# A change to a kernel

A Trainium2 kernel in raw Bass for eight cores. Each change is traced through the code before it is run; then its result is given, and at the end why.

## The reference

~~~python
import numpy as np
import jax
import jax.numpy as jnp
def _softmax(x, axis=-1):
    return jax.nn.softmax(x, axis=axis)
def _gelu(x):
    return jax.nn.gelu(x, approximate=True)
def _silu(x):
    return jax.nn.silu(x)
def _sigmoid(x):
    return jax.nn.sigmoid(x)
def _layernorm(x, axis=-1, eps=1e-5):
    m = jnp.mean(x, axis=axis, keepdims=True)
    v = jnp.var(x, axis=axis, keepdims=True)
    return (x - m) / jnp.sqrt(v + eps)
def _scatter_add(tgt, idx, src, axis=0):
    return tgt.at[idx].add(src)
def _segment_sum(src, seg, n):
    return jax.ops.segment_sum(src, seg, n)
kernel_name = 'mk_sandwich_d1_jaxref_1024_01be95'
def setup_inputs(seed: int = 0):
    np.random.seed(seed)
    _w = jnp.asarray
    def _L0_attn_setup():
        import jax, jax.numpy as jnp
        import numpy as np
        key = jax.random.key(seed)
        k1, k2, k3 = jax.random.split(key, 3)
        N, S, D = (8, 2048, 1024)
        x = jax.random.normal(k1, (N, S, D), dtype=jnp.float32)
        std = np.sqrt(2.0 / D).astype(np.float32)
        w_lhs = jax.random.normal(k2, (1, 1, D), dtype=jnp.float32) * std
        w_rhs = jax.random.normal(k3, (1, 1, D), dtype=jnp.float32) * std
        return {'x': x, 'w_lhs': w_lhs, 'w_rhs': w_rhs}
    _L0_attn_in = _L0_attn_setup()
    def _L0_ffn_setup():
        import jax, jax.numpy as jnp
        import numpy as np
        N_EXPERTS = 8
        TOP_K = 2
        D_MODEL = 1024
        HIDDEN = 4096
        ROUTED_H = 1024
        BATCH, SEQ = (2, 4096)
        key = jax.random.key(seed)
        ks = jax.random.split(key, 8)
        std = 0.02
        return {'x': jax.random.normal(ks[0], (BATCH, SEQ, D_MODEL), dtype=jnp.float32), 'w12': std * jax.random.normal(ks[1], (N_EXPERTS, 2 * ROUTED_H, D_MODEL), dtype=jnp.float32), 'w3': std * jax.random.normal(ks[2], (N_EXPERTS, D_MODEL, ROUTED_H), dtype=jnp.float32), 'shared_w1': std * jax.random.normal(ks[3], (HIDDEN, D_MODEL), dtype=jnp.float32), 'shared_w2': std * jax.random.normal(ks[4], (HIDDEN, D_MODEL), dtype=jnp.float32), 'shared_w3': std * jax.random.normal(ks[5], (D_MODEL, HIDDEN), dtype=jnp.float32), 'router_w': std * jax.random.normal(ks[6], (N_EXPERTS, D_MODEL), dtype=jnp.float32), 'expert_bias': jnp.zeros((N_EXPERTS,), dtype=jnp.float32)}
    _L0_ffn_in = _L0_ffn_setup()
    _d = {
        "L0_attn_x": _L0_attn_in["x"],
        "L0_attn_w_lhs": _L0_attn_in["w_lhs"],
        "L0_attn_w_rhs": _L0_attn_in["w_rhs"],
        "L0_ffn_w12": _L0_ffn_in["w12"],
        "L0_ffn_w3": _L0_ffn_in["w3"],
        "L0_ffn_shared_w1": _L0_ffn_in["shared_w1"],
        "L0_ffn_shared_w2": _L0_ffn_in["shared_w2"],
        "L0_ffn_shared_w3": _L0_ffn_in["shared_w3"],
        "L0_ffn_router_w": _L0_ffn_in["router_w"],
        "L0_ffn_expert_bias": _L0_ffn_in["expert_bias"],
    }
    _x0 = _d["L0_attn_x"]
    _d["L0_attn_x"] = jax.random.normal(jax.random.fold_in(jax.random.key(seed), 1), (8, 2048, 1024), dtype=_x0.dtype)
    del _x0
    return _d
def reference(L0_attn_x, L0_attn_w_lhs, L0_attn_w_rhs, L0_ffn_w12, L0_ffn_w3, L0_ffn_shared_w1, L0_ffn_shared_w2, L0_ffn_shared_w3, L0_ffn_router_w, L0_ffn_expert_bias):
    def _L0_attn_ref(x, w_lhs, w_rhs):
        import jax, jax.numpy as jnp
        import numpy as np
        lhs = x * w_lhs
        rhs = x * w_rhs
        scores = jnp.einsum('nsd,ntd->nst', lhs, rhs)
        attn = jax.nn.softmax(scores, axis=2)
        return jnp.einsum('nst,ntd->nsd', attn, x)
    def _L0_ffn_ref(x, w12, w3, shared_w1, shared_w2, shared_w3, router_w, expert_bias):
        import jax, jax.numpy as jnp
        import numpy as np
        N_EXPERTS = 8
        TOP_K = 2
        D_MODEL = 1024
        HIDDEN = 4096
        ROUTED_H = 1024
        BATCH, SEQ = (2, 4096)
        b, s, d = x.shape
        xf = x.reshape(-1, d)
        shared = jax.nn.silu(xf @ shared_w1.T) * (xf @ shared_w2.T) @ shared_w3.T
        scores = jax.nn.sigmoid(xf @ router_w.T)
        _, top_idx = jax.lax.top_k(scores + expert_bias, TOP_K)
        mask = jax.nn.one_hot(top_idx, N_EXPERTS, dtype=xf.dtype).sum(axis=-2)
        gates = scores * mask
        h12 = jnp.einsum('td,ehd->teh', xf, w12)
        h1, h2 = jnp.split(h12, 2, axis=-1)
        h = jax.nn.silu(h1) * h2 * gates[:, :, None]
        routed = jnp.einsum('teh,edh->td', h, w3)
        return (shared + routed).reshape(b, s, d)
    x = L0_attn_x
    x = x + _layernorm(_L0_attn_ref(_layernorm(x, axis=-1), L0_attn_w_lhs, L0_attn_w_rhs), axis=-1)
    x = x + _layernorm(_L0_ffn_ref(_layernorm(x, axis=-1), L0_ffn_w12, L0_ffn_w3, L0_ffn_shared_w1, L0_ffn_shared_w2, L0_ffn_shared_w3, L0_ffn_router_w, L0_ffn_expert_bias), axis=-1)
    return x
~~~

## The kernel

This version passes the check below. Parts that the changes do not touch are left out, as marked.

~~~python
import numpy as np
import concourse.bass as bass
import concourse.mybir as mybir
from concourse.bass_utils import run_bass_kernel_spmd
F32 = mybir.dt.float32
BF16 = mybir.dt.bfloat16
I32 = mybir.dt.int32
U32 = mybir.dt.uint32
AX = mybir.AxisListType.X
ALU = mybir.AluOpType
ACT = mybir.ActivationFunctionType
P = 128
D = 1024
NCD = D // P
H_SH = 4096
NEXP = 8
RH = 1024
EPS = 1e-5
# ... lines 19 to 27 stand in the diff
NR = 4
NCST = 2 * NR * NEXP + NB + NEXP
def _act_table_idx(nc, set_name):
    from concourse.hw_specs import get_activation_tables
    for idx, name in enumerate(get_activation_tables(nc.m.arch).keys()):
        if name == set_name:
            return idx
    raise KeyError(set_name)
def build_program():
# ... lines 37 to 56 stand in the diff
        fb = int(np.prod(shape[1:])) * mybir.dt.size(dtype)
        assert 0 <= off and off + fb <= ARENA_B, (name, off)
        return nc.alloc_sbuf_tensor_at(name, shape, dtype, offset=SB_BASE + off)
    a_fm = sb_at("afm", [P, NCD, T], BF16, 0)
    n1_fm = sb_at("n1fm", [P, NCD, T], BF16, 32 * KB)
    n1_tm = [sb_at(f"n1tm{i}", [P, D], BF16, (68 + 2 * i) * KB) for i in range(NT)]
    P_T = [sb_at(f"pt{b}", [P, NT, QB], BF16, (100 + 16 * b) * KB) for b in range(NQB)]
# ... lines 64 to 77 stand in the diff
    s_w12 = [[s_all[b][n - 2][:, 0:2 * n, :].rearrange("p (n k) (c q) -> p n k c q", k=2, q=P)
              for n in (2, 3)] for b in range(2)]
    s_w3 = [[s_all[b][n - 2][:, 2 * n:3 * n, :] for n in (2, 3)] for b in range(2)]
    e_all = [sb_at(f"eall_{h}", [P, 12, KB], BF16, e_off[h]) for h in range(2)]
# ... lines 82 to 100 stand in the diff
        fb = int(np.prod(shape[1:])) * mybir.dt.size(dtype)
        pp += (fb + 63) // 64 * 64
        return t
    wlv = sb_seq("wlv", [P, NCD], F32)
    wrv = sb_seq("wrv", [P, NCD], F32)
    wprod = sb_seq("wprod", [P, NCD], F32)
    tinyv = sb_seq("tinyv", [P, 1], F32)
# ... lines 108 to 115 stand in the diff
    ltri = sb_seq("ltri", [P, P], BF16)
    rwt_sb = sb_seq("rwt", [P, NCD, NEXP], BF16)
    RC = NR * NEXP
    csts = sb_seq("csts", [P, NCST], F32)
    biasr, iotaE, thr, base0 = (csts[:, 0:RC], csts[:, RC:2 * RC], csts[:, 2 * RC:2 * RC + NB],
                                csts[:, 2 * RC + NB:NCST])
    sc, vsc, mx8, ixf, E1, E2, tmp, prod = (
        sb_seq(n, [P, RC], F32) for n in ("sc", "vsc", "mx8", "ixf", "E1", "E2", "tmp", "prod"))
    ix8 = sb_seq("ix8", [P, RC], U32)
    M = sb_seq("M", [P, RC], BF16)
    base, cnt8, nb8, inc8, st8, one8, delta = (
        sb_seq(n, [P, NEXP], F32) for n in ("base", "cnt8", "nb8", "inc8", "st8", "one8", "delta"))
    slot = [sb_seq(f"slot{k}", [P, NT], F32) for k in range(2)]
# ... lines 129 to 135 stand in the diff
    shift = sb_seq("shift", [P, NT], F32)
    mvy, mv2 = (sb_seq(n, [P, 2 * NT], F32) for n in ("mvy", "mv2"))
    vey, ry, d2y, ve2, r2, nm2, den = (
# ... lines 139 to 145 stand in the diff
        def alloc(self, name, shape, dtype=F32):
            g = nc.psum_tensor(name, shape, dtype)
            h = g.__enter__()
            self.gs.append(g)
# ... lines 150 to 164 left out
    tp2 = phC.alloc("tp2", [P, NCD, P], BF16)
    phC.close()
    phD = Ps()
    hp = [[phD.alloc(f"h{k}p{b}", [P, 512], F32) for k in (1, 2)] for b in "ab"]
    ob = [phD.alloc(f"ob{i}", [P, 512], F32) for i in range(4)]
# ... lines 170 to 177 left out
    def mksem(name):
        g = nc.semaphore(name)
        h = g.__enter__()
        sem_guards.append(g)
# ... lines 182 to 188 stand in the diff
    names += [f"sct{i}" for i in range(len(n2tm))]
    S = {n: mksem(n) for n in names}
    cnt = {n: 0 for n in names}
    _sem_name = {id(S[n]): n for n in names}
    def inc(s, n=1):
        cnt[_sem_name[id(s)]] += n
        return cnt[_sem_name[id(s)]]
    def cur(s):
        return cnt[_sem_name[id(s)]]
    ops = {"sync": [], "gpsimd": [], "tensor": [], "scalar": [], "vector": []}
    def E(eng, fn, drain=False):
        ops[eng].append((fn, drain))
    def W(eng, s, v):
        E(eng, lambda e, s=s, v=v: e.wait_ge(s, v))
    def dma(eng, out_ap, in_ap, s):
        v = inc(s, 16)
        E(eng, lambda e, o=out_ap, i=in_ap, ss=s: e.dma_start(out=o, in_=i).then_inc(ss, 16))
# ... lines 206 to 220 left out
    def wt(eng, tok):
        if tok is None:
            return
        if tok[0] == "dec":
            E(eng, lambda e: e.wait_ge(S[tok[1]], tok[2]).then_inc(S[tok[1]], -tok[2]))
        elif tok[0] == "peek":
            W(eng, S[tok[1]], tok[2])
        elif waited.get((eng, tok[0]), 0) < tok[1]:
            waited[(eng, tok[0])] = tok[1]
            W(eng, S[tok[0]], tok[1])
    def put(eng, fn, sem, drain=False):
        v = inc(S[sem])
        E(eng, lambda e: fn(e).then_inc(S[sem], 1), drain)
        return (sem, v)
    def give(eng, fn, sem):
        E(eng, lambda e: fn(e).then_inc(S[sem], 1))
    def credit(eng, sem, n=1):
        E(eng, lambda e: e.sem_inc(S[sem], n))
    def mm(out, lhsT, rhs, start, stop):
# ... lines 240 to 253 stand in the diff
                we_d[2 * k + h, :, 4 * q * KB:(4 * q + 4) * KB].rearrange("p (a b) -> p a b", b=KB),
# ... lines 255 to 260 stand in the diff
    x_free, x_tok = {}, {}
    def x_load(n, buf):
        wt("sync", x_free.get(buf))
        x_tok[n] = load("sync", x_r[buf][:], x_tiled[n % NT], f"xl{buf}")
# ... lines 265 to 273 left out
    for t_, o_ in ((idnb[:], cst_d[:, P:2 * P]), (onesb[:], cst_d[:, 0:P]), (ltri[:], cst_d[:, 2 * P:3 * P]),
                   (rwt_sb[:].rearrange("p c e -> p (c e)"), rwt_d[:, :])):
        cg_tok = load("gpsimd", t_, o_, "s_cg")
    E("vector", lambda e: e.memset(mhalf[:], -0.5))
    E("vector", lambda e: e.memset(tinyv[:], 1e-30))
    E("vector", lambda e: e.memset(zrow[:], 0.0))
    z_tok = put("vector", lambda e: e.memset(zf[:], 0.0), "dve")
    wt("gpsimd", z_tok)
    wt("scalar", z_tok)
    wt("tensor", cg_tok)
    def moments(src, i, mv_):
        b = i % 2
        V(lambda e: e.bn_stats(bns[b][:, 0:6], src[:, 0:512]), False)
        V(lambda e: e.bn_stats(bns[b][:, 6:12], src[:, 512:1024]))
        V(lambda e: e.bn_aggr(mv_[:, 2 * i:2 * i + 2], bns[b][:]))
# ... lines 289 to 339 left out
    def ln1_bound(i):
# ... lines 341 to 353 left out
        row = lnb[blk % 2]
        brow_free[blk] = put("scalar", lambda e: e.activation(
            row[:], brow[blk % 2][:], ACT.Ln, bias=tinyv[0:1, :]), "act", drain=True)
# ... lines 357 to 380 left out
    for s in range(NT + 3):
# ... lines 382 to 397 left out
        for _ in range(2):
            if ready:
                scores(*ready.pop(0))
        if s == NT - 1:
# ... lines 402 to 408 stand in the diff
    for g in ready:
        scores(*g)
        exps()
    z_done = ("s_z", cur(S["s_z"]))
# ... lines 413 to 439 left out
    def y2(g):
# ... lines 441 to 451 left out
        t = put("vector", lambda e: e.tensor_scalar(
            ve2[:, s], mv2[:, 2 * g + 1:2 * g + 2], float(EPS), None, ALU.add), "dve")
        r2_tok[g] = rsqrt(g, r2, ve2, t)
        wt("sync", y_free[g])
        x2_tok[g] = load("sync", x2s_tiled[g], x2t[o][:], f"x2{o}")
        if g + 4 < NT:
            x_load(NT + g + 4, g % 4)
    def n2a(g):
        o = g % 2
        s = slice(g, g + 1)
        wt("vector", r2_tok[g])
# ... lines 463 to 480 stand in the diff
                E("tensor", f)
        wt("vector", tp2_tok[g])
        n2_tok[g] = put("vector", lambda e: e.tensor_copy(n2_t[:, :, tile(g)], tp2[:]), "dve")
    def logits(g):
        wt("tensor", n2_tok[g])
        wt("tensor", pos_free.get(g // NR - 1))
        for c in range(NCD):
            f = mm(logit[:, (g % NR) * NEXP:(g % NR + 1) * NEXP], n2_fm[c][:, tile(g)], rwt_sb[:, c, :], c == 0, c == NCD - 1)
            if c == NCD - 1:
# ... lines 490 to 496 stand in the diff
    def over(t, n):
        return t[:].rearrange("p (o e) -> p o e", o=1).to_broadcast([P, n, NEXP])
    def route_a(q):
        wt("scalar", logit_tok[NR * q + NR - 1])
        wt("scalar", idx_tok.get(q - 1))
        t = put("scalar", lambda e: e.activation(sc[:], logit[:, 0:RC], ACT.Sigmoid), "act")
        wt("vector", t)
        wt("vector", c_tok)
        V(lambda e: e.tensor_add(vsc[:], sc[:], biasr))
        for i in range(NR):
            s = slice(i * NEXP, (i + 1) * NEXP)
            E("vector", lambda e, s=s: e.max(mx8[:, s], vsc[:, s]), i == NR - 1)
        for i in range(NR):
            s = slice(i * NEXP, (i + 1) * NEXP)
            E("vector", lambda e, s=s: e.max_index(ix8[:, s], mx8[:, s], vsc[:, s]), i == NR - 1)
        V(lambda e: e.tensor_copy(ixf[:], ix8[:]))
        for k, Ek in enumerate((E1, E2)):
            best = e3(ixf)[:, :, k:k + 1]
# ... lines 515 to 522 stand in the diff
            f = mm(logit[:, RPOS + (i + 1) * NEXP:RPOS + (NR + 1) * NEXP].rearrange("p (i e) -> p i e", e=NEXP),
                   onesb[:], M[:, i * NEXP:(i + 1) * NEXP].rearrange("p (o e) -> p o e", o=1).to_broadcast([P, n, NEXP]),
                   False, i == NR - 1)
            if i == NR - 1:
# ... lines 527 to 537 stand in the diff
        V(lambda e: e.tensor_tensor(
            e3(tmp), logit[:, RPOS:RPOS + RC].rearrange("p (i e) -> p i e", e=NEXP), over(base, NR), ALU.add))
        pos_free[q] = put("vector", lambda e: e.tensor_add(
            base[:], base[:], logit[:, RPOS + RC:RPOS + RC + NEXP]), "dve")
        for k, Ek in enumerate((E1, E2)):
            V(lambda e, Ek=Ek: e.tensor_mul(prod[:], Ek[:], tmp[:]))
# ... lines 544 to 550 stand in the diff
        for k in range(2):
            v = inc(S[f"sct{b}"], 16)
# ... lines 553 to 563 stand in the diff
    for g in range(NT):
        av(g)
# ... lines 566 to 573 stand in the diff
        q, s = divmod(g - 6, NR)
# ... lines 575 to 592 stand in the diff
    pair_free = [y_free[NT - 2], y_free[NT - 1]]
    bank_free = [None] * 4
    grp = [0]
    bank_i = [0]
    banks = [0, 1]
# ... lines 598 to 613 stand in the diff
        w = s_w12[sl][n - 2]
# ... lines 615 to 621 stand in the diff
                    E("tensor", f)
            if k == 0:
# ... lines 624 to 627 left out
                ta = put("scalar", lambda e: e.activation(sg[pr][:], hp[pr][0][:], ACT.Silu), "act")
# ... lines 629 to 631 left out
                if mid is not None:
# ... lines 633 to 636 left out
        tv = put("vector", lambda e: e.tensor_mul(SG[b][j][:], sg[pr][:], hp[pr][1][:]), "dve")
        pair_free[pr] = tv
        last_p1[0] = toks[1]
        if hooks:
# ... lines 641 to 650 stand in the diff
            for h in range(2):
# ... lines 652 to 661 stand in the diff
                wt("vector", t)
# ... lines 663 to 672 stand in the diff
        return t
    regs = {}
    for eng, et in (("tensor", nc.tensor), ("scalar", nc.scalar), ("vector", nc.vector), ("sync", nc.sync)):
        regs[eng] = [nc.alloc_register(et.engine, f"{n}_{eng}") for n in ("blo", "bhi")]
# ... lines 677 to 681 left out
    def loop(eng, body):
# ... lines 683 to 688 left out
        def f(e):
            with e.If_lt(lo, hi):
                with e.Fori(lo, hi) as i:
                    i.min_val, i.max_val = 0, 38
                    reg["i"] = i
                    for fn, dr in inner:
                        fn(e)
                        if dr:
                            e.drain()
# ... lines 698 to 721 left out
    def e_S2():
        wt("tensor", ("dec", "cr_gt", 1))
        wt("tensor", ("dec", "cr_of", 1))
        for h in range(2):
            for j in range(NCD):
                f = mm(ob[h][:], GT[:, j, :], e_w3[j // 4][:, j % 4, h * 512:(h + 1) * 512],
                       j == 0, j == NCD - 1)
                if j == NCD - 1:
                    give("tensor", f, "cr_o")
                else:
                    E("tensor", f)
    def act_h(half):
        wt("scalar", ("dec", f"cr_h1{'ab'[half]}", 1))
        give("scalar", lambda e: e.activation(sg[half][:], hp[half][0][:], ACT.Silu), f"cr_s{'ab'[half]}")
    def act_out():
        wt("scalar", ("dec", "cr_o", 1))
        wt("scalar", ("dec", "cr_ys", 16))
# ... lines 739 to 755 stand in the diff
        for eng in ("tensor", "scalar", "vector"):
            load_regs(eng, gs_i[0:1, k:k + 1], ge_i[0:1, k:k + 1])
            E(eng, lambda e, eng=eng: e.reg_add(regs[eng][0], regs[eng][0], 1))
        wt("tensor", e_loaded[(k, 0)])
        wt("tensor", ("dec", "cr_xT", 1))
        wt("tensor", pair_free[0])
# ... lines 762 to 768 stand in the diff
        wt("tensor", pair_free[1])
# ... lines 770 to 776 stand in the diff
        for b in (BT, 0, 1):
            wt("tensor", bank_free[b])
# ... lines 779 to 789 left out
        def act_turn(i):
            act_h(0)
            act_h(1)
# ... lines 793 to 800 stand in the diff
        loop("vector", dve_turn)
        pair_free[0], pair_free[1] = ("dec", "cr_ha", 1), None
        bank_free[0], bank_free[1] = ("dec", "cr_of", 1), None
        bank_free[BT], bank_free[BX] = None, ("peek", "cr_xT", 1)
# ... lines 805 to 814 left out
    def r_last():
# ... lines 816 to 819 left out
    def r_blocks():
        bank_free[BT] = pos_free[NT // NR - 1]
        bank_free[BX] = n2_tok[NT - 1]
        V(lambda e: e.drain(), False)
# ... lines 824 to 834 left out
        V(lambda e: e.tensor_copy(ge_i[:], inc8[:]))
        state["tab"] = put("vector", lambda e: e.tensor_copy(gs_i[:], st8[:]), "dve", drain=True)
    def r_out():
        V(lambda e: e.scalar_tensor_tensor(delta[:], st8[:], float(P), base0, ALU.mult, ALU.subtract))
        for k in range(2):
            V(lambda e, k=k: e.tensor_tensor(
                e3(rhot), iotaE[:, 0:NEXP].rearrange("p (o e) -> p o e", o=1).to_broadcast([P, NT, NEXP]),
                eF[k][:].rearrange("p (i o) -> p i o", o=1).to_broadcast([P, NT, NEXP]), ALU.is_equal))
            V(lambda e: e.tensor_tensor(e3(rprod), e3(rhot), over(delta, NT), ALU.mult))
# ... lines 844 to 851 stand in the diff
        row, past = (nc.alloc_register(nc.sync.engine, n) for n in ("row", "past"))
# ... lines 853 to 878 stand in the diff
        loop("sync", sp_turn)
    def then(*fs):
        def f():
            for g, a in fs:
# ... lines 883 to 948 stand in the diff
        V(lambda e: e.drain(), False)
        V(lambda e: e.bn_stats(bnst[b][:, 0:6], a[:, 0:512]), False)
        V(lambda e: e.bn_stats(bnst[b][:, 6:12], a[:, 512:1024]))
        V(lambda e: e.bn_aggr(mv[:, 2 * i:2 * i + 2], bnst[b][:]))
        t = put("vector", lambda e: e.tensor_scalar(
            vpe[:, i:i + 1], mv[:, 2 * i + 1:2 * i + 2], float(EPS), None, ALU.add), "dve")
# ... lines 955 to 966 left out
    def final_out(i):
# ... lines 968 to 974 left out
        t = put("scalar", lambda e: e.activation(osb[b][:], acc[i][:], ACT.Identity,
                                                 bias=nmr[:, i:i + 1], scale=rstd[:, i:i + 1]), "act")
        wt("gpsimd", t)
        wt("gpsimd", state[("x2", i)])
        state[("add", i)] = put("gpsimd", lambda e: e.tensor_tensor(
            osb[b][:], osb[b][:], x2r[i % NX2][:], ALU.add), "pool")
        wt("sync", state[("add", i)])
        state[("out", i)] = load("sync", out_tiled[i, :, :], osb[b][:], f"os{b}")
        if i + NX2 < NT:
# ... lines 984 to 994 stand in the diff
                tok = p1(u, tb, j, None if k is None else expert_mid)
                if before_e0:
                    dve_X()
                if k is not None:
# ... lines 999 to 1001 left out
                elif state.get("next_e") is not None:
                    k = state.pop("next_e")
# ... lines 1004 to 1025 stand in the diff
            banks[:] = [0, 1, 2, 3]
        if u < NEXP:
            expert(u, pending)
            pending = None
    pending()
    for i in (NT - 2, NT - 1):
        wt("sync", state[("out", i)])
    with nc.Block() as block:
        def emit(eng, name):
            for f, dr in ops[name]:
                f(eng)
                if dr:
                    eng.drain()
        @block.sync
        def _(eng):
            emit(eng, "sync")
        @block.gpsimd
        def _(eng):
            emit(eng, "gpsimd")
        @block.tensor
        def _(eng):
            emit(eng, "tensor")
        @block.scalar
        def _(eng):
            emit(eng, "scalar")
        @block.vector
        def _(eng):
# ... lines 1053 to 1056 left out
def _tiles(w12, w3, n):
    a = w12.reshape(2, n, P, NCD, P).transpose(4, 1, 0, 3, 2).reshape(P, n * 2 * D)
    b = w3.T.reshape(n, P, D).transpose(1, 0, 2).reshape(P, n * D)
    return np.ascontiguousarray(np.concatenate([a, b], axis=1))
def _prep_inputs(L0_attn_x, L0_attn_w_lhs, L0_attn_w_rhs, L0_ffn_w12, L0_ffn_w3,
                 L0_ffn_shared_w1, L0_ffn_shared_w2, L0_ffn_shared_w3,
                 L0_ffn_router_w, L0_ffn_expert_bias):
    f = lambda a: np.asarray(a, dtype=np.float32)
    x = f(L0_attn_x)
    w1, w2, w3s = f(L0_ffn_shared_w1), f(L0_ffn_shared_w2), f(L0_ffn_shared_w3)
# ... lines 1067 to 1073 stand in the diff
    we = np.empty((2 * NEXP, P, 12 * KB), np.float32)
    for e in range(NEXP):
        for hf in range(2):
            s = slice(hf * 512, (hf + 1) * 512)
            a = np.stack([w12[e, :RH][s], w12[e, RH:][s]]).reshape(2, 512, NCD, P).transpose(3, 0, 2, 1)
            b = w3[e][:, s].T.reshape(4, P, D).transpose(1, 0, 2)
            we[2 * e + hf, :, :8 * KB] = a.reshape(P, 8 * KB)
            we[2 * e + hf, :, 8 * KB:] = b.reshape(P, 4 * KB)
    rwt = np.ascontiguousarray(f(L0_ffn_router_w).reshape(NEXP, NCD, P).transpose(2, 1, 0).reshape(P, NCD * NEXP))
    wl = np.ascontiguousarray(f(L0_attn_w_lhs).reshape(NCD, P).T)
    wr = np.ascontiguousarray(f(L0_attn_w_rhs).reshape(NCD, P).T)
    bias = np.tile(f(L0_ffn_expert_bias).reshape(1, NEXP), (P, NR))
# ... lines 1086 to 1105 left out
~~~

## The check

Each version is built for the chip and then run in the instruction-level simulator with its race detector on. The run must end, and the outputs must be finite and agree with the reference within bounds. A version can fail by a data race, a semaphore race, a deadlock, NaN or inf, wrong values, a read of memory that it has not written, or a refusal by the build. The simulator fills memory that was never written with NaN and refuses most reads of bytes that still belong to an earlier tile.

## Change 1, to the kernel above

~~~diff
--- before.py
+++ after.py
@@ -19,9 +19,11 @@
 KB = 1024
 NT = 16
 T = NT * P
-S_UNITS = [3, 3, 3, 3, 3, 3, 3, 3, 3, 2, 3]
-NSU = len(S_UNITS)
-assert sum(S_UNITS) * P == H_SH
+S_PIECES = [3, 3, 3, 3, 3, 3, 3, 3, 3, 3, 2]
+UNITS = [[(0, 0), (1, 1)]] + [[(u + 1, (u + 1) % 2)] for u in range(1, 8)] + [[(9, 1), (10, 0)]]
+NSU = len(UNITS)
+assert sum(S_PIECES) * P == H_SH
+DG = D + 2 * NEXP
 NB = 16
 XS_BLOCKS = NEXP * NB + 2
 YS_BLOCKS = 40
@@ -37,20 +39,20 @@
     QB = 512
     NQB = T // QB
     QT_PER_B = QB // P
-    nc = bass.Bass("TRN2", target_bir_lowering=False)
+    nc = bass.Bass("TRN2", target_bir_lowering=False, dynamic_dma_scratch_size=8 * KB)
     x_d = nc.dram_tensor("x", [T, D], F32, kind="ExternalInput").ap()
     wl_d = nc.dram_tensor("wl", [P, NCD], F32, kind="ExternalInput").ap()
     wr_d = nc.dram_tensor("wr", [P, NCD], F32, kind="ExternalInput").ap()
     ws_d = [nc.dram_tensor(f"ws{u}", [P, n * 3 * KB], F32, kind="ExternalInput").ap()
-            for u, n in enumerate(S_UNITS)]
+            for u, n in enumerate(S_PIECES)]
     we_d = nc.dram_tensor("we", [2 * NEXP, P, 12 * KB], F32, kind="ExternalInput").ap()
     rwt_d = nc.dram_tensor("rwt", [P, NCD * NEXP], F32, kind="ExternalInput").ap()
     cst_d = nc.dram_tensor("cst", [P, 3 * P + NCST], F32, kind="ExternalInput").ap()
     x2s_d = nc.dram_tensor("x2s", [T, D], F32, kind="Internal").ap()
-    xs_d = nc.dram_tensor("xs", [XS_BLOCKS * P, D], BF16, kind="Internal").ap()
+    xs_d = nc.dram_tensor("xs", [XS_BLOCKS * P, DG], BF16, kind="Internal").ap()
     ys_d = nc.dram_tensor("ys", [YS_BLOCKS * P, D], F32, kind="Internal").ap()
     out_d = nc.dram_tensor("out", [T, D], F32, kind="ExternalOutput").ap()
-    ARENA_B = 207 * KB
+    ARENA_B = 215 * KB
     _arena = nc.alloc_sbuf_tensor("arena0", [P, ARENA_B], mybir.dt.uint8)
     SB_BASE = nc.lookup_mloc(_arena).addr
     def sb_at(name, shape, dtype, off):
@@ -64,14 +66,15 @@
     x_off = [164, 168, 172, 192, 148, 152, 156, 160]
     x_r = [sb_at(f"xr{b}", [P, D], F32, o * KB) for b, o in enumerate(x_off)]
     sq = [sb_at(f"sq{b}", [P, NCD, P], BF16, (176 + 2 * b) * KB) for b in range(2)]
-    zrow = sb_at("zrow", [P, D], BF16, 180 * KB)
-    lnb = [sb_at(f"lnb{b}", [1, 512], F32, o * KB) for b, o in enumerate((182, 188))]
+    lnb = [sb_at(f"lnb{b}", [1, 512], F32, o * KB) for b, o in enumerate((180, 182))]
     negb_row = sb_at("negb", [1, T], BF16, 184 * KB)
+    zrow = sb_at("zrow", [P, DG], BF16, 188 * KB)
     n2_t = sb_at("n2fm", [P, NCD, T], BF16, 0)
     n2_fm = [n2_t[:, c, :] for c in range(NCD)]
     x2t = [sb_at(f"x2t{b}", [P, D], F32, (176 + 4 * b) * KB) for b in range(2)]
-    n2_off = [64, 66, 184, 186] + [100 + 2 * b for b in range(8)]
-    n2tm = [sb_at(f"n2tm{b}", [P, D], BF16, o * KB) for b, o in enumerate(n2_off)]
+    n2_off = [184 * KB, 184 * KB + 2 * DG, 206 * KB] + [100 * KB + 2 * DG * b for b in range(7)]
+    n2_buf = [0, 1, 2, 3, 4, 5, 6, 7, 8, 9, 0, 1, 3, 4, 5, 6]
+    n2tm = [sb_at(f"n2tm{b}", [P, DG], BF16, o) for b, o in enumerate(n2_off)]
     s_off = [32 * KB, 50 * KB]
     e_off = [68 * KB, 92 * KB]
     s_all = [[sb_at(f"sall_{b}_{n}", [P, n * 3, KB], BF16, s_off[b]) for n in (2, 3)] for b in range(2)]
@@ -82,19 +85,25 @@
     e_w12 = [e_all[h][:, 0:8, :].rearrange("p (k c2) (c1 q) -> p k (c2 c1) q", k=2, q=512) for h in range(2)]
     e_w3 = [e_all[h][:, 8:12, :] for h in range(2)]
     acc = [sb_at(f"acc{i}", [P, D], F32, (116 + 4 * i) * KB) for i in range(NT)]
-    xT = sb_at("xT", [P, NCD, P], BF16, 180 * KB)
-    xst = sb_at("xst", [P, D], BF16, 182 * KB)
-    G = sb_at("G", [P, D], BF16, 184 * KB)
-    GT = sb_at("GT", [P, NCD, P], BF16, 186 * KB)
-    sg = [sb_at(f"sg{b}", [P, 512], F32, (188 + 2 * b) * KB) for b in range(2)]
-    ysb = sb_at("ysb", [P, D], F32, 192 * KB)
-    SG = [[sb_at(f"SG{b}_{j}", [P, 512], BF16, (196 + 3 * b + j) * KB) for j in range(3)] for b in range(2)]
-    rprod, rhot = (sb_at(n, [P, P], F32, (192 * KB + i * 512)) for i, n in enumerate(("rprod", "rhot")))
-    yg = [[sb_at(f"yg{b}_{k}", [P, D], F32, (68 + 8 * b + 4 * k) * KB) for k in range(2)] for b in range(3)]
+    ffn_off = [180 * KB]
+    def sb_ffn(name, shape, dtype):
+        o = ffn_off[0]
+        ffn_off[0] += (int(np.prod(shape[1:])) * mybir.dt.size(dtype) + 63) // 64 * 64
+        return sb_at(name, shape, dtype, o)
+    xT = sb_ffn("xT", [P, NCD, P], BF16)
+    xst = sb_ffn("xst", [P, DG], BF16)
+    G = sb_ffn("G", [P, D], BF16)
+    GT = sb_ffn("GT", [P, NCD, P], BF16)
+    sg = [sb_ffn(f"sg{b}", [P, 512], F32) for b in range(2)]
+    ysb = sb_ffn("ysb", [P, D], F32)
+    SG_off = ffn_off[0]
+    SG = [[sb_ffn(f"SG{b}_{j}", [P, 512], BF16) for j in range(6)] for b in range(2)]
+    SG_end = ffn_off[0]
+    rprod, rhot = (sb_at(n, [P, P], F32, (193 * KB + i * 512)) for i, n in enumerate(("rprod", "rhot")))
     NX2 = 4
     x2r = [sb_at(f"x2r{b}", [P, D], F32, (92 + 4 * b) * KB) for b in range(NX2)]
     osb = [sb_at(f"osb{b}", [P, D], F32, (108 + 4 * b) * KB) for b in range(2)]
-    pp = 196 * KB
+    pp = SG_off
     def sb_seq(name, shape, dtype):
         nonlocal pp
         t = sb_at(name, shape, dtype, pp)
@@ -108,8 +117,8 @@
     zf = sb_seq("zf", [P, P], F32)
     mv1 = sb_seq("mv1", [P, 2 * NT], F32)
     ve1, r1, nm1 = (sb_seq(n, [P, NT], F32) for n in ("ve1", "r1", "nm1"))
-    assert pp <= 202 * KB
-    pp = 202 * KB
+    assert pp <= 206 * KB and 206 * KB + 2 * DG <= SG_end
+    pp = SG_end
     mhalf = sb_seq("mhalf", [P, 1], F32)
     onesb = sb_seq("onesb", [P, P], BF16)
     idnb = sb_seq("idnb", [P, P], BF16)
@@ -129,7 +138,7 @@
     eF = [sb_seq(f"eF{k}", [P, NT], F32) for k in range(2)]
     idy = [sb_seq(f"idy{k}", [P, NT], U32) for k in range(2)]
     idx = [sb_seq(f"idx{k}", [P, NT], U32) for k in range(2)]
-    gt = [sb_seq(f"gate{k}", [P, NT], F32) for k in range(2)]
+    gate = sb_seq("gate", [P, NEXP], F32)
     gs_i = sb_seq("gs_i", [P, NEXP], I32)
     ge_i = sb_seq("ge_i", [P, NEXP], I32)
     gap_i = sb_seq("gap_i", [P, NEXP], I32)
@@ -139,7 +148,7 @@
         sb_seq(n, [P, NT], F32) for n in ("vey", "ry", "d2y", "ve2", "r2", "nm2", "den"))
     bns = [sb_seq(f"bns{b}", [P, 12], F32) for b in range(2)]
     mv, vpe, rstd, nmr, bnst = mv2, ve2, r2, nm2, bns
-    assert pp <= 207 * KB - 64, f"persist overflow {pp}"
+    assert pp <= ARENA_B, f"persist overflow {pp}"
     class Ps:
         def __init__(self):
             self.gs = []
@@ -182,7 +191,7 @@
         return h
     names = ("s_c s_w s_cg s_z x20 x21 "
              "pe act dve pool ws0 ws1 we0 we1 "
-             "yg0 yg1 yg2 xr0 xr1 xr2 xr3 os0 os1 "
+             "yg0 yg1 yg2 yg3 yk0 yk1 yk2 yk3 xr0 xr1 xr2 xr3 os0 os1 "
              "cr_ha cr_hb cr_h1a cr_h2a cr_h1b cr_h2b cr_sa cr_sb cr_tp cr_gt cr_o cr_of "
              "cr_xp cr_xT cr_xl cr_xf cr_y cr_ys").split()
     names += [f"xl{i}" for i in range(8)]
@@ -240,14 +249,13 @@
         return lambda e: e.matmul(out, lhsT, rhs, start=start, stop=stop, skip_group_check=True)
     def load(eng, out, in_, sem):
         return (sem, dma(eng, out, in_, S[sem]))
-    def load_s_unit(u):
-        n = S_UNITS[u]
-        sl = u % 2
+    def load_s_piece(p):
+        n, sl = S_PIECES[p], slot_of[p]
         dma("gpsimd", s_all[sl][n - 2][:, 0:2 * n, :],
-            ws_d[u][:, 0:n * 2 * KB].rearrange("p (a b) -> p a b", b=KB), S[f"ws{sl}"])
+            ws_d[p][:, 0:n * 2 * KB].rearrange("p (a b) -> p a b", b=KB), S[f"ws{sl}"])
         dma("gpsimd", s_all[sl][n - 2][:, 2 * n:3 * n, :],
-            ws_d[u][:, n * 2 * KB:n * 3 * KB].rearrange("p (a b) -> p a b", b=KB), S[f"ws{sl}"])
-        s_loaded[u] = (f"ws{sl}", cur(S[f"ws{sl}"]))
+            ws_d[p][:, n * 2 * KB:n * 3 * KB].rearrange("p (a b) -> p a b", b=KB), S[f"ws{sl}"])
+        s_loaded[p] = (f"ws{sl}", cur(S[f"ws{sl}"]))
     def load_e_half(k, h):
         for q in range(3):
             dma("gpsimd", e_all[h][:, 4 * q:4 * q + 4, :],
@@ -255,6 +263,8 @@
                 S[f"we{h}"])
         e_loaded[(k, h)] = (f"we{h}", cur(S[f"we{h}"]))
     s_loaded, e_loaded = {}, {}
+    slot_of = {p: sl for unit in UNITS for p, sl in unit}
+    tiles_of = [[(p, sl, j) for p, sl in unit for j in range(S_PIECES[p])] for unit in UNITS]
     def V(fn, drain=True):
         E("vector", fn, drain)
     NXB = len(x_r)
@@ -402,7 +412,7 @@
             wt("sync", z_tok)
             for z in range(XS_BLOCKS // 13):
                 dma("sync", xs_z[:, z * 13:(z + 1) * 13, :],
-                    zrow[:].rearrange("p (o d) -> p o d", o=1).to_broadcast([P, 13, D]), S["s_z"])
+                    zrow[:].rearrange("p (o d) -> p o d", o=1).to_broadcast([P, 13, DG]), S["s_z"])
             for z in range(32, YS_BLOCKS):
                 dma("sync", ys_z[:, z], zf[:].rearrange("p (a d) -> p a d", a=1).to_broadcast([P, NCD, P]), S["s_z"])
     exps()
@@ -463,18 +473,17 @@
         t = put("vector", lambda e: e.tensor_scalar(
             nm2[:, s], mv2[:, 2 * g:2 * g + 1], r2[:, s], -1.0, ALU.mult, ALU.mult), "dve")
         wt("scalar", t)
-        buf = g % 12
-        if g == 4:
+        buf = n2_buf[g]
+        if g == 3:
             wt("scalar", av_tok[3])
-        if g >= 12:
-            wt("scalar", sct[g - 12])
+        wt("scalar", buf_free.get(buf))
         n2a_tok[g] = put("scalar", lambda e: e.activation(
-            n2tm[buf][:], x2t[o][:], ACT.Identity, bias=nm2[:, s], scale=r2[:, s]), "act")
+            n2tm[buf][:, 0:D], x2t[o][:], ACT.Identity, bias=nm2[:, s], scale=r2[:, s]), "act")
     def n2t(g):
         wt("tensor", n2a_tok[g])
         wt("tensor", n2_tok.get(g - 1))
         for c in range(NCD):
-            f = lambda e, c=c: e.transpose(tp2[:, c, :], n2tm[g % 12][:, c * P:(c + 1) * P], idnb[:])
+            f = lambda e, c=c: e.transpose(tp2[:, c, :], n2tm[n2_buf[g]][:, c * P:(c + 1) * P], idnb[:])
             if c == NCD - 1:
                 tp2_tok[g] = put("tensor", f, "pe")
             else:
@@ -490,7 +499,7 @@
                 logit_tok[g] = put("tensor", f, "pe")
             else:
                 E("tensor", f)
-    pos_free, pos_tok, idx_tok, sct = {}, {}, {}, {}
+    pos_free, pos_tok, idx_tok, sct, buf_free, M_tok = {}, {}, {}, {}, {}, {}
     RPOS = 128
     def e3(t, n=NEXP):
         return t[:].rearrange("p (i e) -> p i e", e=n)
@@ -515,8 +524,16 @@
             V(lambda e, Ek=Ek, best=best: e.tensor_tensor(
                 e3(Ek), iotaE.rearrange("p (i e) -> p i e", e=NEXP), best.to_broadcast([P, NR, NEXP]), ALU.is_equal),
               k == 1)
-        tm = put("vector", lambda e: e.tensor_add(M[:], E1[:], E2[:]), "dve")
-        wt("tensor", tm)
+        M_tok[q] = put("vector", lambda e: e.tensor_add(M[:], E1[:], E2[:]), "dve", drain=True)
+        for i in range(NR):
+            s = slice(i * NEXP, (i + 1) * NEXP)
+            E("vector", lambda e, i=i, s=s: e.tensor_mul(
+                n2tm[n2_buf[NR * q + i]][:, D:DG].bitcast(F32), M[:, s], sc[:, s]))
+        for k in range(2):
+            E("vector", lambda e, k=k: e.tensor_copy(eF[k][:, NR * q:NR * q + NR],
+                                                     e3(ixf)[:, :, k:k + 1].rearrange("p i o -> p (i o)")), k == 1)
+    def ranks(q):
+        wt("tensor", M_tok[q])
         E("tensor", mm(logit[:, RPOS:RPOS + RC], ltri[:], M[:], True, False))
         for i in range(NR):
             n = NR - i
@@ -527,11 +544,6 @@
                 pos_tok[q] = put("tensor", f, "pe")
             else:
                 E("tensor", f)
-        for k, Ek in enumerate((E1, E2)):
-            V(lambda e, Ek=Ek: e.tensor_mul(prod[:], Ek[:], sc[:]))
-            V(lambda e, k=k: e.reduce_sum(gt[k][:, NR * q:NR * q + NR], e3(prod), axis=AX), False)
-            E("vector", lambda e, k=k: e.tensor_copy(eF[k][:, NR * q:NR * q + NR],
-                                                     e3(ixf)[:, :, k:k + 1].rearrange("p i o -> p (i o)")), True)
     def route_b(q):
         cols = slice(NR * q, NR * q + NR)
         wt("vector", pos_tok[q])
@@ -544,7 +556,7 @@
             V(lambda e, k=k: e.reduce_sum(slot[k][:, cols], e3(prod), axis=AX))
             idx_tok[q] = put("vector", lambda e, k=k: e.tensor_copy(idx[k][:, cols], slot[k][:, cols]), "dve")
     def scatter(i):
-        b = i % 12
+        b = n2_buf[i]
         wt("gpsimd", idx_tok[i // NR])
         wt("gpsimd", n2a_tok[i])
         wt("gpsimd", z_done)
@@ -553,11 +565,12 @@
             E("gpsimd", lambda e, k=k: e.indirect_dma_start(
                 out=xs_d[:, :], out_offset=bass.IndirectOffsetOnAxis(ap=idx[k][:, i:i + 1], axis=0),
                 in_=n2tm[b][:], in_offset=None).then_inc(S[f"sct{b}"], 16))
-        sct[i] = (f"sct{b}", v)
+        sct[i] = buf_free[b] = (f"sct{b}", v)
     for g in range(4):
         x_load(NT + g, g)
     wt("gpsimd", mm_s[0])
-    load_s_unit(0)
+    load_s_piece(0)
+    load_s_piece(1)
     wt("vector", z_done)
     wt("scalar", z_done)
     load_table(TBL_SIG)
@@ -566,8 +579,9 @@
         y1(g)
         if g >= 1:
             n2a(g - 1)
-        if g >= 3:
-            logits(g - 3)
+        if g >= 6 and (g - 6) % NR == 0:
+            for i in range(g - 6, g - 6 + NR):
+                logits(i)
         if g >= 2:
             n2t(g - 2)
         y2(g)
@@ -575,18 +589,19 @@
         if q >= 0 and s == 0:
             route_a(q)
         if q >= 0 and s == 1:
+            ranks(q)
+        if q >= 0 and s == 2:
             route_b(q)
-        if g >= 7:
-            scatter(g - 7)
+        if g >= 8:
+            scatter(g - 8)
     load_table(TBL_SILU)
     def n2_turn(g):
         if g == NT - 2:
             n2a(NT - 1)
-            logits(NT - 3)
         n2t(g)
         if g == NT - 1:
-            logits(NT - 2)
-            logits(NT - 1)
+            for i in range(NT - NR, NT):
+                logits(i)
     wt("gpsimd", av_tok[NT - 1])
     load_e_half(0, 0)
     BT, BX = 2, 3
@@ -598,16 +613,17 @@
     SG_free = [None, None]
     nblk = [0]
     state = {}
-    s_done, e_done = {}, {}
+    e_done = {}
     rel = []
     hooks = []
     post = {"u": None}
     def p1(u, tb, j, mid=None):
         pr = grp[0] % 2
         grp[0] += 1
-        sl, n = u % 2, S_UNITS[u]
+        piece, sl, jl = tiles_of[u][j]
+        n = S_PIECES[piece]
         b = nblk[0] % 2
-        wt("tensor", s_loaded[u])
+        wt("tensor", s_loaded[piece])
         wt("tensor", pair_free[pr])
         wt("tensor", n2_tok.get(4 * tb + 3))
         q = slice(tb * 512, (tb + 1) * 512)
@@ -615,7 +631,7 @@
         toks = []
         for k in range(2):
             for c in range(NCD):
-                f = mm(hp[pr][k][:], w[:, j, k, c, :], n2_fm[c][:, q], c == 0, c == NCD - 1)
+                f = mm(hp[pr][k][:], w[:, jl, k, c, :], n2_fm[c][:, q], c == 0, c == NCD - 1)
                 if c == NCD - 1:
                     toks.append(put("tensor", f, "pe"))
                 else:
@@ -641,10 +657,10 @@
             hooks.pop(0)()
         return tv
     rel_act = []
+    last_add = [None]
     last_p1 = [None]
     def p2(u, tb, b, ready):
-        sl, n = u % 2, S_UNITS[u]
-        w = s_w3[sl][n - 2]
+        tiles = tiles_of[u]
         wt("tensor", ready)
         for tt in range(4):
             ti = tb * 4 + tt
@@ -652,10 +668,11 @@
                 k = banks[bank_i[0] % len(banks)]
                 bank_i[0] += 1
                 wt("tensor", bank_free[k])
-                for j in range(n):
-                    f = mm(ob[k][:], SG[b][j][:, tt * P:(tt + 1) * P], w[:, j, h * 512:(h + 1) * 512],
-                           j == 0, j == n - 1)
-                    if j == n - 1:
+                for j, (piece, sl, jl) in enumerate(tiles):
+                    w = s_w3[sl][S_PIECES[piece] - 2]
+                    f = mm(ob[k][:], SG[b][j][:, tt * P:(tt + 1) * P], w[:, jl, h * 512:(h + 1) * 512],
+                           j == 0, j == len(tiles) - 1)
+                    if j == len(tiles) - 1:
                         t = put("tensor", f, "pe")
                     else:
                         E("tensor", f)
@@ -663,10 +680,13 @@
                 a = acc[ti][:, h * 512:(h + 1) * 512]
                 if u == 0 and ti == NT - 1:
                     wt("vector", x2_tok[NT - 2])
+                if u == NSU - 1:
+                    wt("vector", yk_tok[ti])
                 if u == 0:
                     bank_free[k] = put("vector", lambda e, a=a, k=k: e.tensor_copy(a, ob[k][:]), "dve")
                 else:
                     bank_free[k] = put("vector", lambda e, a=a, k=k: e.tensor_add(a, a, ob[k][:]), "dve")
+                last_add[0] = bank_free[k]
             if u == NSU - 1:
                 final_stats(ti)
         SG_free[b] = t
@@ -739,17 +759,19 @@
         give("scalar", lambda e: e.activation(ysb[:, 0:512], ob[0][:], ACT.Copy), "cr_y")
         wt("scalar", ("dec", "cr_o", 1))
         give("scalar", lambda e: e.activation(ysb[:, 512:1024], ob[1][:], ACT.Copy), "cr_y")
-    def dve_h(half):
+    def dve_h(half, k):
         ab = "ab"[half]
         wt("vector", ("dec", f"cr_s{ab}", 1))
         wt("vector", ("dec", f"cr_h2{ab}", 1))
-        give("vector", lambda e: e.tensor_mul(G[:, half * 512:(half + 1) * 512], sg[half][:], hp[half][1][:]),
+        give("vector", lambda e: e.scalar_tensor_tensor(
+            G[:, half * 512:(half + 1) * 512], sg[half][:], gate[:, k:k + 1], hp[half][1][:], ALU.mult, ALU.mult),
              f"cr_h{ab}")
     def dve_T():
         wt("vector", ("dec", "cr_tp", 1))
         give("vector", lambda e: e.tensor_copy(GT[:], tps[:]), "cr_gt")
     def dve_X():
         wt("vector", ("dec", "cr_xp", 1))
+        V(lambda e: e.tensor_copy(gate[:], xst[:, D:DG].bitcast(F32)))
         credit("vector", "cr_xf")
         give("vector", lambda e: e.tensor_copy(xT[:], xps[:]), "cr_xT")
     def expert(k, pending):
@@ -762,7 +784,7 @@
         e_h(0, 0)
         e_h(0, 1)
         act_h(0)
-        dve_h(0)
+        dve_h(0, k)
         if pending is not None:
             pending()
         wt("tensor", e_loaded[(k, 1)])
@@ -770,7 +792,7 @@
         e_h(1, 0)
         e_h(1, 1)
         act_h(1)
-        dve_h(1)
+        dve_h(1, k)
         wt("tensor", bank_free[BX])
         e_X()
         dve_X()
@@ -793,8 +815,8 @@
             act_out()
         def dve_turn(i):
             dve_T()
-            dve_h(0)
-            dve_h(1)
+            dve_h(0, k)
+            dve_h(1, k)
             dve_X()
         loop("tensor", pe_turn)
         loop("scalar", act_turn)
@@ -844,8 +866,8 @@
             V(lambda e: e.reduce_sum(vpe[:], e3(rprod), axis=AX))
             state["idy"] = put("vector", lambda e, k=k: e.tensor_add(idy[k][:], vpe[:], slot[k][:]), "dve", drain=True)
     def blocks_begin():
-        for i in range(4, NT):
-            wt("sync", sct[i])
+        for b in buf_free:
+            wt("sync", buf_free[b])
         load_regs("sync", gs_i[0:1, 0:1], ge_i[0:1, NEXP - 1:NEXP])
         ends = [nc.alloc_register(nc.sync.engine, f"end{k}") for k in range(NEXP - 1)]
         gaps = [nc.alloc_register(nc.sync.engine, f"gap{k}") for k in range(NEXP - 1)]
@@ -853,26 +875,26 @@
         for k in range(NEXP - 1):
             E("sync", lambda e, k=k: e.reg_load(ends[k], ge_i[0:1, k:k + 1]))
             E("sync", lambda e, k=k: e.reg_load(gaps[k], gap_i[0:1, k:k + 1]))
-        def rows(block):
-            def f(e):
-                g = block()
-                e.reg_mov(row, g)
-                for k in range(NEXP - 1):
-                    e.reg_alu(past, g, ends[k], op=ALU.is_ge)
-                    e.reg_alu(past, past, gaps[k], op=ALU.mult)
-                    e.reg_add(row, row, past)
-                r = e.snap(row, min_val=0, max_val=XS_BLOCKS - 1)
-                e.dma_start(out=xst[:], in_=xs_d[bass.ts(r, P), :]).then_inc(S["cr_xl"], 16)
-            E("sync", f)
+        def place(e):
+            e.reg_mov(row, ahead)
+            for k in range(NEXP - 1):
+                e.reg_alu(past, ahead, ends[k], op=ALU.is_ge)
+                e.reg_alu(past, past, gaps[k], op=ALU.mult)
+                e.reg_add(row, row, past)
+        def rows(e):
+            r = e.snap(row, min_val=0, max_val=XS_BLOCKS - 1)
+            e.dma_start(out=xst[:], in_=xs_d[bass.ts(r, P), :]).then_inc(S["cr_xl"], 16)
         ahead = nc.alloc_register(nc.sync.engine, "ahead")
         E("sync", lambda e: e.dma_start(out=xst[:], in_=xs_d[0:P, :]).then_inc(S["cr_xl"], 16))
+        E("sync", lambda e: e.reg_mov(ahead, 1))
+        E("sync", place)
         wt("sync", ("dec", "cr_xf", 1))
-        E("sync", lambda e: e.reg_mov(ahead, 1))
-        rows(lambda: ahead)
+        E("sync", rows)
         def sp_turn(i):
+            E("sync", lambda e: e.reg_add(ahead, ahead, 1))
+            E("sync", place)
             wt("sync", ("dec", "cr_xf", 1))
-            E("sync", lambda e: e.reg_add(ahead, ahead, 1))
-            rows(lambda: ahead)
+            E("sync", rows)
             wt("sync", ("dec", "cr_y", 2))
             credit("sync", "cr_of")
             E("sync", lambda e: e.dma_start(out=ys_d[bass.ts(i(), P), :], in_=ysb[:]).then_inc(S["cr_ys"], 16))
@@ -883,66 +905,38 @@
                 g(*a)
         return f
     def e0_load():
-        for i in range(4, 12):
-            wt("gpsimd", sct[i])
+        for b in buf_free:
+            wt("gpsimd", buf_free[b])
         load_e_half(0, 1)
-    def s1_load():
-        for i in (12, 13):
-            wt("gpsimd", sct[i])
-        load_s_unit(1)
-    hooks += [then((n2_turn, (NT - 2,)), (scatter, (9,))),
-              then((n2_turn, (NT - 1,)), (scatter, (10,))),
-              then((r_last, ()), (scatter, (11,))),
-              then((route_b, (NT // NR - 1,)), (r_blocks, ()), (scatter, (12,)), (e0_load, ())),
+    hooks += [then((n2_turn, (NT - 2,)), (route_b, (2,)), (scatter, (8,))),
+              then((n2_turn, (NT - 1,)), (scatter, (9,))),
+              then((r_last, ()), (scatter, (10,))),
+              then((ranks, (3,)), (scatter, (11,))),
+              then((route_b, (3,)), (r_blocks, ()), (scatter, (12,))),
               then((r_out, ()), (scatter, (13,))),
-              then((scatter, (14,)), (scatter, (15,)), (blocks_begin, ()), (s1_load, ()))]
-    yg_tok, yg_free = {}, {}
-    def gather(i):
-        b = i % 3
-        if i == 0:
-            wt("gpsimd", e_done[(NEXP - 1, "act")])
-            wt("gpsimd", ("peek", "cr_ys", 16))
-            wt("gpsimd", e_done[NEXP - 1])
-        wt("gpsimd", yg_free.get(b))
-        for k in range(2):
-            v = inc(S[f"yg{b}"], 16)
-            E("gpsimd", lambda e, k=k: e.indirect_dma_start(
-                out=yg[b][k][:], out_offset=None, in_=ys_d[:, :],
-                in_offset=bass.IndirectOffsetOnAxis(ap=idy[k][:, i:i + 1], axis=0)).then_inc(S[f"yg{b}"], 16))
-        yg_tok[i] = (f"yg{b}", v)
-    def combine(i):
-        b = i % 3
-        if i % 2 == 0:
-            wt("vector", yg_tok[i])
-            V(lambda e: e.drain(), False)
-            for k in range(2):
-                yg_free[b] = put("vector", lambda e, k=k: e.scalar_tensor_tensor(
-                    acc[i][:], yg[b][k][:], gt[k][:, i:i + 1], acc[i][:], ALU.mult, ALU.add), "dve", drain=True)
-            return
-        wt("scalar", yg_tok[i])
-        for k in range(2):
-            t = put("scalar", lambda e, k=k: e.activation(
-                yg[b][k][:], yg[b][k][:], ACT.Copy, scale=gt[k][:, i:i + 1]), "act")
-        wt("gpsimd", t)
-        t = put("gpsimd", lambda e: e.tensor_tensor(yg[b][0][:], yg[b][0][:], yg[b][1][:], ALU.add), "pool")
-        late.append((i, b, t))
-    late = []
-    def combine_late():
-        if late:
-            i, b, t = late.pop(0)
-            wt("vector", t)
-            V(lambda e: e.drain(), False)
-            yg_free[b] = put("vector", lambda e: e.tensor_add(acc[i][:], acc[i][:], yg[b][0][:]), "dve", drain=True)
-            if i + 3 < NT:
-                gather(i + 3)
-    def combine_hook(i):
-        def f():
-            combine_late()
+              then((scatter, (14,)), (scatter, (15,)), (blocks_begin, ()), (e0_load, ()))]
+    yk_tok = {}
+    def gathers():
+        wt("gpsimd", e_done[(NEXP - 1, "act")])
+        wt("gpsimd", ("peek", "cr_ys", 16))
+        wt("gpsimd", e_done[NEXP - 1])
+        wt("gpsimd", last_add[0])
+        first = {}
+        def gather(i, k):
+            s = f"{'yg' if k == 0 else 'yk'}{i % 4}"
+            v = inc(S[s], 16)
+            E("gpsimd", lambda e: e.indirect_dma_start(
+                out=acc[i][:], out_offset=None, in_=ys_d[:, :],
+                in_offset=bass.IndirectOffsetOnAxis(ap=idy[k][:, i:i + 1], axis=0),
+                compute_op=ALU.add).then_inc(S[s], 16))
+            return (s, v)
+        for i in range(NT + 2):
             if i < NT:
-                combine(i)
-                if i % 2 == 0 and i + 3 < NT:
-                    gather(i + 3)
-        return f
+                first[i] = gather(i, 0)
+            if i >= 2:
+                wt("gpsimd", first[i - 2])
+                wt("gpsimd", yk_tok.get(i - 6))
+                yk_tok[i - 2] = gather(i - 2, 1)
     def final_stats(i):
         b = i % 2
         a = acc[i]
@@ -984,11 +978,12 @@
             x2_load(i + NX2)
     pending = None
     for u in range(NSU):
+        nt = len(tiles_of[u])
         for tb in range(4):
             b = nblk[0] % 2
-            for j in range(S_UNITS[u]):
-                k = u - 1 if j == 0 and tb == 0 and 1 <= u <= NEXP else None
-                before_e0 = u == 0 and tb == 3 and j == S_UNITS[0] - 1
+            for j in range(nt):
+                k = u - 1 if j == 0 and tb == 0 and u >= 1 else None
+                before_e0 = u == 0 and tb == 3 and j == nt - 1
                 if before_e0:
                     wt("tensor", bank_free[BX])
                     e_X()
@@ -1004,22 +999,22 @@
                     wt("gpsimd", e_done[k - 1])
                     load_e_half(k, 0)
                     load_e_half(k, 1)
-                if j == 0 and pending is not None:
+                    load_s_piece(UNITS[u + 1][0][0])
+                if j == min(1, tb) and pending is not None:
                     pending()
                     pending = None
                 if u == NEXP and tb == 0 and j == 1:
-                    for i in range(3):
-                        gather(i)
+                    gathers()
                     for i in range(NX2):
                         x2_load(i)
-                    hooks += [combine_hook(i) for i in range(NT + 1)]
             def pend(u=u, tb=tb, b=b, tok=tok):
                 t = p2(u, tb, b, tok)
-                if tb == 3:
-                    s_done[u] = t
-                    if u + 2 < NSU:
-                        wt("gpsimd", t)
-                        load_s_unit(u + 2)
+                if tb == 3 and u == 0:
+                    wt("gpsimd", t)
+                    load_s_piece(UNITS[1][0][0])
+                if tb == 3 and u == NSU - 2:
+                    wt("gpsimd", t)
+                    load_s_piece(UNITS[-1][1][0])
             pending = pend
             nblk[0] += 1
         if u == 0:
@@ -1067,7 +1062,7 @@
     w12, w3 = f(L0_ffn_w12), f(L0_ffn_w3)
     shared = {}
     h = 0
-    for u, n in enumerate(S_UNITS):
+    for u, n in enumerate(S_PIECES):
         s = slice(h, h + n * P)
         shared[f"ws{u}"] = _tiles(np.stack([w1[s], w2[s]]), w3s[:, s], n)
         h += n * P
~~~

### Trace

1. The hunks, in order.
- Constants: `S_PIECES`, `UNITS` (NSU = 9, units 0 and 8 hold two pieces), `DG` = 1040.
- Scratch 8 KiB, `ARENA_B` 215 KiB, `xs` rows of DG.
- `lnb`, `zrow`, ten `n2tm` buffers chosen by `n2_buf`.
- FFN buffers packed from 180 KiB, `SG` 2×6, `rprod`/`rhot` at 193 KiB, `yg` removed, `gate` replaces `gt`.
- Semaphores `yg3`, `yk0..3`; `load_s_piece`, `tiles_of`.
- `n2a` uses `buf_free`, `n2a`/`n2t` use `n2_buf`; `route_a` writes gates into `n2tm[..][:, D:DG]`; `ranks` split off; the main loop is re-timed.
- `p1`/`p2` by tile; `dve_h` multiplies by `gate`; `dve_X` copies `gate` from `xst`.
- Sync `place`/`rows`; hooks; `gathers` accumulates into `acc`; piece loads in the unit loop; host names.

2. Space. 224 − 8 = 216 KiB, arena 215 KiB. From 184320: xT 2048, xst 2112, G 2048, GT 2048, sg 4096, ysb 4096, so ysb is 196672–200768 and `SG_off` = 200768. `SG_end` = 213056. `206*KB + 2*DG` = 213024 ≤ 213056. The persistent part has 7104 bytes. Printed items: constant matrices 768, rwt 128, csts 384, eight RC tables 1024, ix8 128, M 64, seven 64-byte tables 448, slot/eF/idy/idx 512, gate and three tables 256, shift 64, mvy/mv2 256, seven tables 448, bns 128, mhalf 64. That is about 4.7 KiB, which fits. `n2tm[2]` (210944–213024) lies over `SG[1][3]` (from 209984), `SG[1][4]` and `SG[1][5]`.

3. Is `n2tm[2]` free when `SG[1][3]` is written? Only tile 2 uses buffer 2; `scatter(2)` is issued at g = 10. `SG[1][3]` is written on vector at u=0, tb=1, j=3, the tenth `p1`. Vector needs a path to the end of that scatter's read. `n2a(12)` waits `buf_free[3]`, and `n2a(10)`, `n2a(11)` wait buffers 0, 1. No `n2a` waits `sct2`. `blocks_begin` waits it on sync and `e0_load` on gpsimd, at hook 7 (seventh `p1`). Vector's first wait that descends from those is in the `p1` at tb=3, j=5, via `cr_xl`, just ahead of `dve_X`. So at tb=1 vector has no such path through them.

4. Is there an indirect route? Gpsimd executes `wt("gpsimd", ...)` and DMAs but waits on no `sct` before `e0_load`. After `e0_load`, gpsimd issues `load_e_half(0, 1)`, waited by tensor only in `expert(0)`, after unit 0. The `rsqrt` on gpsimd precedes `e0_load`, as its last call is `y2(15)`. In the passing version `n2_off` 64, 66, 184, 186 covered tiles 0–3, each waited by `n2a(12..15)` through `sct[g - 12]`, and `SG` overlapped no `n2tm`. That wait for tile 2 went with the change. The printed lines show no wait on `sct2` that reaches vector between the DMA read of `n2tm[2]` and the vector write of `SG[1][3]`: bytes 210944–211008 are shared. Lines 624–636 of `p1` and `r_last` are left out; `rel_act` is not shown being filled. On what is printed a write-after-read race against a DMA is likely.

5. `buf_free` timing. `n2a(10)` is traced at g = 11; `scatter(0)` at g = 8, so the token exists. Tile 11 (buf 1): g = 12, `scatter(1)` at 9. Tile 12 (buf 3): g = 13, `scatter(3)` at 11. Tile 13 (buf 4): g = 14, `scatter(4)` at 12. Tile 14 (buf 5): g = 15, `scatter(5)` at 13. Tile 15 (buf 6): hook 1, `scatter(6)` at 14. All are found. Buffers 3–9 end at 102400 + 14560 = 116960, below `acc[0]` at 118784.

6. Gate columns. `route_a(q)` runs at g = 6, 10, 14 and in `r_last`. For q=2 it writes tiles 10, 11 into buffers 0, 1; vector follows the sigmoid on scalar, which follows `n2a(10)`, `n2a(11)` and their waits. `scatter(i)` waits `idx_tok`, a later vector put after drains. `scatter(0)` at g = 8 follows `route_b(0)` at g = 8; `scatter(8)` follows `route_b(2)` in hook 1. The fp32 view starts at byte 2048 of a buffer whose base is a multiple of 32. This closes.

7. `logits` at g = 6 covers tiles 0–3; `n2_tok[3]` comes from `n2t(3)` at g = 5. `pos_free.get(q-1)` is set at g = 8 for g = 10, at 12 for 14, and in hook 1 for hook 2. `idx_tok.get(q-1)` likewise exists. `M` is rewritten only after `route_b(q-1)` waited `pos_tok`.

8. `zrow` at 188 KiB ends at 194592; `n2tm[1]` ends at 188416 + 4160 = 192576, overlapping `zrow` by 64 bytes. `wt("vector", z_done)` and `wt("scalar", z_done)` precede the writes. `x_r[3]` starts at 196608, clear. The same 64 bytes region belongs to `sg[0]`, which starts at 192576, so it only touches the edge.

9. `sg[0]`, `sg[1]` span 192576–196672, and `x_r[3]` starts at 196608: 64 bytes of `sg[1]` overlap it. Its last use is tile 15, read by g = 15, on vector or scalar before the first `p1`; the reading lines are left out. `n2tm[0]`, `n2tm[1]` lie over xst's tail (xst ends 188480), G and GT; `blocks_begin` waits all `buf_free` before loading `xst`. `xT`, `xst` over `x2t[1]` are used late.

10. `dve_X`: the drained `gate` copy comes before `credit("vector", "cr_xf")`, so `rows` cannot overwrite `xst` early. Vector's read follows `cr_xp`, given after the load wait on tensor. `dve_h` precedes `dve_X` in each turn, and the write to `gate` follows its readers on the same queue without a drain, a lesser doubt.

11. Piece loads. Piece 2 (slot 0) loads after unit 0's last `p2`, which `expert(0, pending)` issues. At u=1 the load of piece 3 into slot 1 follows `e_done[0]`, later on tensor than unit 0. At u=7 piece 9 goes to slot 1, last used by unit 6. Piece 10 goes to slot 0 after unit 7's last `p2`. At u=8, k=7, `next_e` handling is partly left out; `UNITS[9]` would be reached only if it is set there.

12. `gathers` at u=8, tb=0, j=1: `pending` was consumed in `expert(7)`, so `last_add[0]` is unit 7's last add. `gather(i-2, 1)` waits `first[i-2]`; `yg` slot reuse at i+4 follows the wait on `first[i]`, and `yk_tok.get(i - 6)` guards `yk`. Vector waits `yk_tok[ti]` before adding. Accumulating DMAs are issued from gpsimd, as required.

13. Weighing. Space, tokens and the gather chain close. The likely unordered pair is `scatter(2)` reading `n2tm[2]` against `tensor_mul(SG[1][3]...)`, met early in unit 0, and independent of timing for a detector that goes by semaphores. A wait in the lines left out of `p1` could close it. The forecast is a data race.

Verdict before the run: it fails with a data race (chance of passing: 25 in 100).

### Result

The version produced NaN or inf.

~~~text
NonfiniteError: n2tm1_83 has 1 nan elements, 0.0007512019230769231%
~~~

## Trying a fix

The message reports one NaN in `n2tm1`; one of 128 × 1040 elements is its 0.00075 percent. `route_a` writes fp32 gates through `n2tm[...][:, D:DG].bitcast(F32)`, and `scatter` reads the row as bf16. Each gate's low 16 mantissa bits then form one bf16 element, which is a NaN when bits 7 to 14 are all ones and bits 0 to 6 are not zero: 254 of 65536 patterns. With 256 nonzero gates per tile, about one is expected. The `tensor_mul` line set it off; `dve_X` has the matching view. A repair must make all 16 columns true bf16 numbers: eight rounded gates and eight remainders, added in `dve_X`. Plain bf16 gates would lose more precision. Step 10's undrained `gate` is closed too, and a wait on step 3's buffer 2 is added.

~~~diff
--- before.py
+++ after.py
@@ -526,8 +526,14 @@
               k == 1)
         M_tok[q] = put("vector", lambda e: e.tensor_add(M[:], E1[:], E2[:]), "dve", drain=True)
+        V(lambda e: e.tensor_mul(prod[:], M[:], sc[:]))
         for i in range(NR):
             s = slice(i * NEXP, (i + 1) * NEXP)
-            E("vector", lambda e, i=i, s=s: e.tensor_mul(
-                n2tm[n2_buf[NR * q + i]][:, D:DG].bitcast(F32), M[:, s], sc[:, s]))
+            E("vector", lambda e, i=i, s=s: e.tensor_copy(
+                n2tm[n2_buf[NR * q + i]][:, D:D + NEXP], prod[:, s]), i == NR - 1)
+        for i in range(NR):
+            s = slice(i * NEXP, (i + 1) * NEXP)
+            E("vector", lambda e, i=i, s=s: e.tensor_tensor(
+                n2tm[n2_buf[NR * q + i]][:, D + NEXP:DG], prod[:, s],
+                n2tm[n2_buf[NR * q + i]][:, D:D + NEXP], ALU.subtract))
         for k in range(2):
             E("vector", lambda e, k=k: e.tensor_copy(eF[k][:, NR * q:NR * q + NR],
@@ -595,4 +601,5 @@
         if g >= 8:
             scatter(g - 8)
+    wt("vector", buf_free[2])
     load_table(TBL_SILU)
     def n2_turn(g):
@@ -772,5 +779,6 @@
     def dve_X():
         wt("vector", ("dec", "cr_xp", 1))
-        V(lambda e: e.tensor_copy(gate[:], xst[:, D:DG].bitcast(F32)))
+        V(lambda e: e.drain(), False)
+        V(lambda e: e.tensor_add(gate[:], xst[:, D:D + NEXP], xst[:, D + NEXP:DG]))
         credit("vector", "cr_xf")
         give("vector", lambda e: e.tensor_copy(xT[:], xps[:]), "cr_xT")
~~~

No fp32 word now passes through a bf16 row, and the sum of the two parts restores a gate to about 16 bits. `prod` is free in `route_a`, since `route_b` drains its readers. The row width and space totals stay. The wait on buffer 2 comes after its scatter was issued, so it cannot deadlock. The main risk is a later fault in the accumulating gathers or in left-out lines, which the early NaN hid. Chance of passing: 72 in 100.

The patched version passed the check.

The run confirms that split gates remove the NaN; it was not run on a chip. The patch removes the bit patterns that the check refused. On the printed lines it mends nothing that a chip would compute wrongly from those bytes, so for the reported NaN it only quiets the check, and it gives up fp32 gates for about 16 bits. No run tested alone the added drain, so its need is not proven; if needless, it and `wt("vector", buf_free[2])` only add order. "A repair must make all 16 columns true bf16 numbers" is false: gates kept outside the bf16 row, as `gt` was, would also do.

## Why change 1 failed

The deciding rule comes from the message: the tile is tested for NaN as bf16, the dtype by which `in_=n2tm[b][:]` reads it. Before the change that line was protected because the tile held only bf16 activations and the gates stayed in `gt`.

On the printed lines only the checker objects to the failing version's gate bytes (the body of `e_X` is left out): the Trainium skill, DMA: Bandwidth & Descriptors, makes an ordinary DMA a memory copy, with a cast only when source and destination dtypes differ, and `dve_X` reads the gates back as F32.

The trace in hindsight. Step 6 went wrong: "The fp32 view starts at byte 2048 of a buffer whose base is a multiple of 32. This closes." It checked order and alignment and assumed fp32 bits could pass under a bf16 view. The printed `n2tm` declaration `[P, DG], BF16`, the `.bitcast(F32)` write and the unchanged `in_=n2tm[b][:]` show the mismatch. `scatter(1)`, the likely reader, is issued at g = 9, before the tenth `p1`.

Steps 3, 4 and 13 forecast a race of `scatter(2)` with `SG[1][3]`. The 64-byte overlap (210944–211008) is counted correctly. The first run stopped on the NaN, and the patched version has a vector wait on buffer 2 before unit 0.

Step 8 is false in one clause: bytes 192512–192576 are the tail of `GT`, not part of `sg[0]`. Step 2's listed items add up to 4672 bytes, about 4.6 KiB and not 4.7; its conclusion that they fit in 7104 bytes stands.

To carry over. When a change stores fp32 values through a `bitcast` inside a bf16 tile, list every instruction that reads those columns, DMAs included, and check the dtype each one reads them as. Under a bf16 view about 1 in 258 arbitrary low halves is NaN, and the simulator's finite check stopped on one.
